# A change to a kernel

A Trainium2 kernel in Tile. Each change is traced through the code before it is run; then its result is given, and at the end why.

## The inputs

From the reference program:

~~~python
kernel_name = 'mk_gps_d1_gnn_r32_6e814c'
~~~

The reference program's inputs, by name, type and shape:

~~~text
x: float32 [3125, 256]
src: int32 [50000]
dst: int32 [50000]
L0_gnn_W: float32 [8, 256, 256]
L0_gnn_att_src: float32 [8, 256]
L0_gnn_att_dst: float32 [8, 256]
L0_gnn_bias_gat: float32 [8, 256]
L0_gnn_gate_weights: float32 [8]
L0_gnn_ln_gamma: float32 [256]
L0_gnn_ln_beta: float32 [256]
L0_gnn_Wo: float32 [256, 256]
L0_gnn_bo: float32 [256]
L0_mix_w_norm1: float32 [256]
L0_mix_w_qkv: float32 [256, 768]
L0_mix_w_out: float32 [256, 256]
L0_mix_b_out: float32 [256]
L0_mix_w_norm2: float32 [256]
L0_ffn_gate_w: float32 [256, 16]
L0_ffn_gate_b: float32 [16]
L0_ffn_w1: float32 [16, 256, 512]
L0_ffn_b1: float32 [16, 512]
L0_ffn_w2: float32 [16, 512, 256]
L0_ffn_b2: float32 [16, 256]
L0_ffn_gamma: float32 [256]
L0_ffn_beta: float32 [256]
~~~

## The kernel

This version passes the check below. Parts that the changes do not touch are left out, as marked.

~~~python
import math
from contextlib import ExitStack
import numpy as np
import concourse.bass as bass
import concourse.tile as tile
from concourse import mybir
from concourse._compat import with_exitstack
F32 = mybir.dt.float32
F16 = mybir.dt.float16
BF16 = mybir.dt.bfloat16
I32 = mybir.dt.int32
U16 = mybir.dt.uint16
AF = mybir.ActivationFunctionType
ALU = mybir.AluOpType
AX = mybir.AxisListType
PSUM = bass.MemoryType.PSUM
DRAM = bass.MemoryType.DRAM
N = 3125
D = 256
H = 8
E = 50000
P = 128
NT = 25
NPAD = NT * P
ROW = 528
F8 = mybir.dt.float8e4
ER, EC = 125, 400
SPAD = 32
SLEN = 51328
NX = 16
FF = 512
CAPX = NT * P
NI = 64
TMID = 1562
FROW = D + 3
EROW = 8 * D + 4
BIGF = 1e30
WS = 64.0
GC = 8
def _windows(sig=4.0, head=256, c_head=8, c_tail=2):
    wins, a = [], 0
    while a < N:
        c, end = (c_head, head) if a < head else (c_tail, N)
        b = a + 1
        while b < end:
            m = E * (math.sqrt((b + 1) / N) - math.sqrt(a / N))
            if m + sig * math.sqrt(m) + (b + 1 - a) > P * c:
                break
            b += 1
        wins.append((a, b - a, c))
        a = b
    return wins
def _groups(wins, most, least=0):
    out = []
    if least:
        wins, out = wins[:-least], [wins[-least:]]
    k = -(-len(wins) // most)
    cut = [len(wins) * i // k for i in range(k + 1)]
    return [wins[i:j] for i, j in zip(cut, cut[1:])] + out
class Plan:
    def __init__(self):
        wins = _windows()
        hg = _groups([w for w in wins if w[2] > 2], 5)
        self.groups = hg + _groups([w for w in wins if w[2] == 2][::-1], 16, 6)
        nodes = np.zeros((P, NT, 4), np.float32)
        p = np.arange(P)
        for t in range(NT):
            n = t * P + p
            nodes[:, t, 0] = np.where(n < N, n, 1e6)
        nodes[:, :, 2] = 1e6
        rows = np.zeros((NT, 3, 2, P), np.float32)
        rows[:, 1] = 1.0
        rows[:, 2, 1] = np.where(np.arange(NPAD).reshape(NT, P) < N, 0.0, 1e5)
        for (n0, nw, c) in wins:
            for j in range(nw):
                t, q = divmod(n0 + j, P)
                rows[t, 2, 1, q] = j
                nodes[q, t, 2] = c * P
            t, q = divmod(n0, P)
            for tt, k in ((t, 1), (t + 1, 0)):
                if tt < NT:
                    rows[tt, 0, k, q] = 1.0
                    rows[tt, 1, k, q] = 0.0
        self.rows = rows
        self.nodes = nodes
        self.jb, self.jb_at, self.jw = [], {}, []
        self.lanes = [len(g) * H for g in self.groups]
        self.kts = []
        for gi, g in enumerate(self.groups):
            lo, hi = min(w[0] for w in g), max(w[0] + w[1] for w in g)
            kts = list(range(lo // P, (hi - 1) // P + 1))
            self.kts.append(kts)
            for kt in kts:
                m = np.zeros((P, P), np.float16)
                mw = np.zeros((P, 16), np.float16)
                for w, (n0, nw, c) in enumerate(g):
                    for j in range(nw):
                        t, q = divmod(n0 + j, P)
                        if t == kt:
                            m[q, w * H:(w + 1) * H] = j + 1
                            mw[q, w] = 1.0
                self.jb_at[gi, kt] = len(self.jb)
                self.jb.append(m)
                self.jw.append(mw)
        self.jb = np.ascontiguousarray(np.stack(self.jb, 1))
        self.jw = np.ascontiguousarray(np.stack(self.jw, 1))
        self.batches = []
        cur, tiles = [], 0
        for gi, g in enumerate(self.groups):
            n = sum(w[2] for w in g)
            if tiles + n > P or gi in (1, len(hg)):
                self.batches.append(cur)
                cur, tiles = [], 0
            cur.append((gi, tiles))
            tiles += n
        self.batches.append(cur)
        nb = len(self.batches)
        self.tcol = np.zeros((P, nb, 2), np.float32)
        self.selt, self.selt_at = [], []
        for b, gs in enumerate(self.batches):
            kts = {}
            for gi, base in gs:
                i = base
                for (n0, nw, c) in self.groups[gi]:
                    kt = n0 // P
                    for cc in range(c):
# ... lines 127 to 130 left out
                        i += 1
            self.selt_at.append([(kt, len(self.selt) + k) for k, kt in enumerate(sorted(kts))])
            self.selt += [kts[kt] for kt in sorted(kts)]
        self.selt = np.ascontiguousarray(np.stack(self.selt, 1))
# ... lines 135 to 140 left out
PLAN = Plan()
CONSTS = {
# ... lines 143 to 151 left out
def bc(ap, n=P):
    return bass.AP(tensor=ap.tensor, offset=ap.offset, ap=[[0, n]] + [list(d) for d in ap.ap])
class Kern:
    def __init__(self, ctx, tc, A, out, dbg=None):
        self.ctx, self.tc, self.nc, self.A, self.out = ctx, tc, tc.nc, A, out
        self.uid = 0
    def pool(self, name, bufs=1, space=None, ctx=None, side=None):
        kw = {} if space is None else {"space": space}
        if side is not None:
            kw["side"] = side
        if space is not DRAM:
            kw["reuse_waits"] = "tile"
        return (ctx or self.ctx).enter_context(self.tc.tile_pool(name=name, bufs=bufs, **kw))
    def t(self, pool, shape, dt, tag, bufs=None):
        self.uid += 1
        kw = {} if bufs is None else {"bufs": bufs}
        return pool.tile(list(shape), dt, tag=tag, name=f"{tag}_{self.uid}", **kw)
    def iotaf(self, pool, shape, pattern, base, mult, tag):
        r = self.t(pool, shape, F32, tag)
        self.nc.gpsimd.iota(r, pattern=pattern, base=base, channel_multiplier=mult,
                            allow_small_or_imprecise_dtypes=True)
        return r
    def rsqrt(self, pool, out, v):
        nc = self.nc
        shp = list(v.shape)
        yi = self.t(pool, shp, I32, "rs_i")
        nc.vector.tensor_scalar(yi, v.bitcast(I32), 1, None, ALU.logical_shift_right)
        y = self.t(pool, shp, F32, "rs_y")
        nc.vector.tensor_scalar(y.bitcast(I32), yi, -1.0, float(0x5F3759DF), ALU.mult, ALU.add)
        t = self.t(pool, shp, F32, "rs_t")
        for i in range(3):
            nc.vector.tensor_mul(t, y, y)
            nc.vector.scalar_tensor_tensor(t, t, -0.5, v, ALU.mult, ALU.mult)
            nc.vector.scalar_tensor_tensor(out if i == 2 else y, t, 1.5, y, ALU.add, ALU.mult)
    def split(self, hi, lo, src):
        nc = self.nc
        nc.scalar.activation(hi, src, AF.Copy)
        nc.vector.tensor_tensor(lo, src, hi, ALU.subtract)
    def three(self, ps, lh, rh, first=True, last=True):
        n = len(lh)
        k = 0
        for (l, r) in zip(lh, rh):
            for (i, j) in ((0, 0), (0, 1), (1, 0)):
                self.nc.tensor.matmul(ps, lhsT=l[i], rhs=r[j], start=(first and k == 0),
                                      stop=(last and k == 3 * n - 1))
                k += 1
    def rows3(self, name, parts, scale):
# ... lines 199 to 202 left out
        for ap, k, mem in parts:
            if mem:
                nc.sync.dma_start(r[:, at:at + k], ap[None, :])
            else:
                nc.vector.tensor_copy(r[:, at:at + k], ap)
            at += k
# ... lines 209 to 218 left out
    def addrow(self, ps, m, row, start, stop, scaled=False):
        one = self.one64 if scaled else self.one3
        self.nc.tensor.matmul(ps, lhsT=one[:, :m], rhs=row, start=start, stop=stop)
    def consts(self):
        nc = self.nc
        cp = self.cp = self.pool("const")
        jp = self.t(cp, [P, P], I32, "jp")
        nc.gpsimd.iota(jp, pattern=[[1, P]], base=0, channel_multiplier=-1)
        self.id16 = self.t(cp, [P, P], F16, "id16")
        nc.vector.tensor_scalar(self.id16, jp, 0.0, None, ALU.is_equal)
        self.id32 = self.t(cp, [P, P], F32, "id32")
        nc.vector.tensor_scalar(self.id32, jp, 0.0, None, ALU.is_equal)
        self.iota = self.t(cp, [P, 1024], F16, "iota")
        nc.gpsimd.iota(self.iota, pattern=[[1, 1024]], base=0, channel_multiplier=0,
                       allow_small_or_imprecise_dtypes=True)
        self.ones32 = self.t(cp, [P, P], F32, "ones32")
        nc.vector.memset(self.ones32, 1.0)
        self.one3 = self.t(cp, [3, P], F16, "one3")
        nc.vector.memset(self.one3, 1.0)
        self.one64 = self.t(cp, [3, P], F16, "one64")
        nc.vector.memset(self.one64, WS)
        self.pcol = self.iotaf(cp, [P, 3], [[0, 3]], 0, 1, "pcol")
        nc.vector.tensor_scalar(self.pcol[:, 1:2], self.pcol[:, 0:1], float(NPAD), None, ALU.add)
        nc.vector.tensor_scalar(self.pcol[:, 2:3], self.pcol[:, 1:2], -1.0, None, ALU.mult)
        self.nodes = self.t(cp, [P, NT, 4], F32, "nodes")
        nc.sync.dma_start(self.nodes, self.A["c_nodes"])
        self.tcol = self.t(cp, list(PLAN.tcol.shape), F32, "tcol")
        nc.sync.dma_start(self.tcol, self.A["c_tcol"])
        self.jw = self.t(cp, list(PLAN.jw.shape), F16, "jw")
        nc.sync.dma_start(self.jw, self.A["c_jw"])
    def gate(self):
        nc, A = self.nc, self.A
        sp = self.sp
        g = self.t(sp, [P, H], F32, "gw")
        nc.sync.dma_start(g, bc(A["L0_gnn_gate_weights"]))
        m = self.t(sp, [P, 1], F32, "gm")
        nc.vector.tensor_reduce(m, g, AX.X, ALU.max)
        nc.vector.tensor_scalar(g, g, m, None, ALU.subtract)
        s = self.t(sp, [P, 1], F32, "gs")
        nc.scalar.activation(g, g, AF.Exp)
        nc.vector.tensor_reduce(s, g, AX.X, ALU.add)
        nc.vector.reciprocal(s, s)
        self.gw = self.t(self.cp, [P, H], F32, "gwn")
        nc.vector.tensor_scalar(self.gw, g, s, None, ALU.mult)
        lane = self.t(sp, [P, P // H, H], F32, "lanem")
        nc.vector.tensor_tensor(lane, self.gw[:, None, :].to_broadcast([P, P // H, H]),
                                self.id32.rearrange("p (a b) -> p a b", b=H), ALU.mult)
        self.glane = self.t(self.cp, [P, 1], F32, "glane")
        nc.vector.tensor_reduce(self.glane, lane.rearrange("p a b -> p (a b)"), AX.X, ALU.add)
        nc.vector.tensor_scalar(self.glane, self.glane, WS, None, ALU.mult)
        bg = self.t(sp, [H, D], F32, "bg")
        nc.sync.dma_start(bg, A["L0_gnn_bias_gat"])
        gh = self.t(sp, [H, 1], F32, "ghh")
        nc.vector.tensor_scalar(gh, self.glane[:H], 1.0 / WS, None, ALU.mult)
        ps = self.t(self.psA, [P, 2 * D], F32, "psA")
        nc.tensor.matmul(ps[:1, :D], lhsT=gh, rhs=bg, start=True, stop=True)
        self.grow = self.rows3("gb", [(ps[:1, :D], D, False)], WS)
    def weights(self):
        nc, A = self.nc, self.A
        sp = self.sw
        att = self.t(sp, [2 * H, D], F32, "att")
        nc.sync.dma_start(att[:H], A["L0_gnn_att_src"])
        nc.sync.dma_start(att[H:], A["L0_gnn_att_dst"])
        pt = self.t(self.psA, [P, 2 * D], F32, "psA")
        for b in range(2):
            nc.tensor.transpose(pt[:, b * 16:(b + 1) * 16], att[:, b * P:(b + 1) * P], self.id32[:16, :16])
        aT = self.t(sp, [P, 2, 2, H], F32, "attT")
        nc.scalar.activation(aT.rearrange("p b s h -> p (b s h)"), pt[:, :32], AF.Copy)
        U = self.t(self.psZ, [P, 2, H, 2], F32, "psZ")
        Wv = A["L0_gnn_W"].rearrange("h (a p) d -> p a h d", p=P)
        for a in range(2):
            nc.sync.dma_start(self.wg[:, a], Wv[:, a])
            for h in range(0, H, 2):
                pw = self.t(self.psA, [P, 2, 2, P], F32, "psA")
                for u in range(2):
                    for b in range(2):
                        nc.tensor.transpose(pw[:, u, b], self.wg[:, a, h + u, b * P:(b + 1) * P], self.id32)
                wT = self.t(sp, [P, 2, 2, P], F32, "wT", bufs=2)
                nc.scalar.activation(wT, pw, AF.Copy)
                for u in range(2):
                    for b in range(2):
                        nc.tensor.matmul(U[:, a, h + u], lhsT=wT[:, u, b], rhs=aT[:, b, :, h + u],
                                         start=(b == 0), stop=(b == 1))
        self.uhl = self.t(self.sp, [P, 2, 2, 2, H], F16, "uhl")
        for a in range(2):
            uv = U[:, a].rearrange("p h s -> p s h")
            nc.vector.tensor_scalar(self.uhl[:, 0, a], uv, WS, None, ALU.mult)
            nc.vector.scalar_tensor_tensor(self.uhl[:, 1, a], uv, WS, self.uhl[:, 0, a], ALU.mult, ALU.subtract)
        self.uhl = self.uhl.rearrange("p k a s h -> p k a (s h)")
    def weights2(self):
        nc, A = self.nc, self.A
        sp, wp, cp = self.sp, self.wp, self.cp
        wn1 = self.t(sp, [P, 2], F32, "wn1")
        nc.sync.dma_start(wn1, A["L0_mix_w_norm1"].rearrange("(a p) -> p a", p=P))
        nc.vector.tensor_scalar(wn1, wn1, WS, None, ALU.mult)
        for a in range(2):
            w = self.t(sp, [P, 768], F32, "wqld", bufs=2)
# ... lines 316 to 329 left out
        self.woT = self.t(wp, [P, 2, D], F32, "woT")
        crow = self.t(self.psS, [P, 512], F32, "psS")
        for a in range(2):
            ps = self.t(self.psA, [P, 2 * D], F32, "psA")
            for b in range(2):
                nc.tensor.transpose(ps[:, b * P:(b + 1) * P], wo[:, b, a * P:(a + 1) * P], self.id32)
            raw = self.t(sp, [P, D], F32, "woraw", bufs=2)
            nc.scalar.activation(raw, ps[:, :D], AF.Copy)
# ... lines 338 to 342 left out
        self.brow = self.rows3("b", [(bo, D, False), (A["L0_mix_b_out"], D, True)], 1.0)
        self.growb = self.rows3("g", [(A["L0_ffn_gate_b"], NX, True)], WS)
        gw = self.t(sp, [P, 2, NX], F32, "fgw")
        nc.sync.dma_start(gw, A["L0_ffn_gate_w"].rearrange("(a p) e -> p a e", p=P))
        nc.vector.tensor_scalar(gw, gw, WS, None, ALU.mult)
        self.fgw = self.t(wp, [P, 2, 2, NX], F16, "fgwhl")
        nc.vector.tensor_copy(self.fgw[:, 0], gw)
        nc.vector.tensor_tensor(self.fgw[:, 1], gw, self.fgw[:, 0], ALU.subtract)
        self.b2 = self.t(wp, [NX, D], F32, "b2")
        nc.sync.dma_start(self.b2, A["L0_ffn_b2"])
# ... lines 353 to 363 left out
    def tables(self):
        dp = self.dp
        self.tab = self.t(dp, [N, ROW], F16, "tab")
        self.xn32 = self.t(dp, [NPAD, D], F32, "xn32")
        self.xTd = self.t(dp, [NT, P, 4 * P], F16, "xTd")
        self.srcp = self.t(dp, [1, SLEN], I32, "srcp")
        self.qT = self.t(dp, [NT, P, D], F32, "qT")
        self.xf = self.t(dp, [N, FROW], F32, "xf")
        self.xb = self.t(dp, [NPAD + P, D], F32, "xb")
        self.we = self.t(dp, [NX, P, 16 * D], F16, "we")
    def table(self):
# ... lines 375 to 378 left out
        CH = 5
        x = self.t(sp, [P, NT, D], F32, "xall")
        rest = N - (NT - 1) * P
        nc.gpsimd.memset(x[:, NT - 1], 0.0)
        for c0 in range(0, NT, CH):
            n = min(CH, NT - 1 - c0)
            (nc.sync if c0 % 2 else nc.scalar).dma_start(
                x[:, c0:c0 + n], A["x"][c0 * P:(c0 + n) * P].rearrange("(c p) d -> p c d", p=P))
        nc.sync.dma_start(x[:rest, NT - 1], A["x"][(NT - 1) * P:N])
        st = self.t(sp, [P, NT, 6], F32, "st")
        mv = self.t(sp, [P, NT, 2], F32, "mv")
        ve = self.t(sp, [P, 2, NT], F32, "ve")
        rs = self.t(sp, [P, 2, NT], F32, "rs")
        nb = self.t(sp, [P, NT], F32, "nb")
        with self.tc.high_priority():
            for t in range(NT):
# ... lines 395 to 397 left out
            self.rsqrt(sp, rs[:, 0], ve[:, 0])
            nc.vector.scalar_tensor_tensor(nb, mv[:, :, 0], -1.0, rs[:, 0], ALU.mult, ALU.mult)
        for c0 in range(0, NT, CH):
            xn = x[:, c0:c0 + CH]
            for i in range(CH):
                t = c0 + i
                if i % 2:
                    nc.scalar.activation(xn[:, i], xn[:, i], AF.Identity, scale=rs[:, 0, t:t + 1], bias=nb[:, t:t + 1])
                else:
                    nc.vector.tensor_scalar(xn[:, i], xn[:, i], rs[:, 0, t:t + 1], nb[:, t:t + 1], ALU.mult, ALU.add)
            tr = self.t(self.xp, [P, CH, ROW], F16, "trow")
            self.split(tr[:, :, 0:D], tr[:, :, D:2 * D], xn)
# ... lines 410 to 418 left out
            for i in range(CH):
                self.three(pa[:, 16 * i:16 * (i + 1)], [(xT[:, i, a], xT[:, i, 2 + a]) for a in range(2)],
                           [(self.uhl[:, 0, a], self.uhl[:, 1, a]) for a in range(2)])
            pv = pa[:, :16 * CH].rearrange("p (c h) -> p c h", c=CH)
            ah, al = (self.asd[:, c0:c0 + CH, k] for k in range(2))
            nc.vector.tensor_scalar(ah, pv, 1.0 / WS, None, ALU.mult)
            nc.vector.scalar_tensor_tensor(al, pv, 1.0 / WS, ah, ALU.mult, ALU.subtract)
            nc.vector.tensor_copy(tr[:, :, 512:528].rearrange("p c (k h) -> p c k h", k=2),
                                  self.asd[:, c0:c0 + CH, :, :H])
            r0, r1 = c0 * P, min(N, (c0 + CH) * P)
            full = (r1 - r0) // P
            nc.sync.dma_start(self.tab[r0:r0 + full * P].rearrange("(c p) d -> p c d", p=P), tr[:, :full])
            if full < CH:
                nc.sync.dma_start(self.tab[r0 + full * P:r1], tr[:rest, full])
            nc.sync.dma_start(self.xTd[c0:c0 + CH].rearrange("c p f -> p c f"), xT.rearrange("p c a b -> p c (a b)"))
        nc.scalar.dma_start(self.xn32.rearrange("(c p) d -> p c d", p=P), x)
        nc.vector.tensor_tensor(ve[:, 1], rs[:, 0], rs[:, 0], ALU.mult)
        nc.vector.tensor_tensor(ve[:, 1], ve[:, 1], mv[:, :, 1], ALU.mult)
        nc.vector.tensor_scalar(ve[:, 1], ve[:, 1], 1e-6, None, ALU.add)
        self.rsqrt(sp, rs[:, 1], ve[:, 1])
        nc.vector.tensor_scalar(self.r1[:, 0], rs[:, 1], 1.0 / WS, None, ALU.mult)
        nc.vector.tensor_scalar(self.r1[:, 1], rs[:, 1], -1.0 / WS, None, ALU.mult)
    def mix1(self, t):
        nc, mx = self.nc, self.mx
# ... lines 443 to 455 left out
        ps = self.t(self.psA, [P, 2 * D], F32, "psA")
# ... lines 457 to 461 left out
        nc.scalar.activation(q2, ps, AF.Relu, scale=r1p)
        nc.scalar.activation(e2, ps, AF.Relu, scale=r1n)
# ... lines 464 to 466 left out
        ps = self.t(self.psA, [P, 2 * D], F32, "psA")
# ... lines 468 to 473 left out
        ps = self.t(self.psA, [P, 2 * D], F32, "psA")
        for a in range(2):
            nc.tensor.transpose(ps[:, a * P:(a + 1) * P], qk[:, 0, a * P:(a + 1) * P], self.id32)
        qT = self.t(mx, [P, D], F32, "m_qT")
        nc.scalar.activation(qT, ps[:, :D], AF.Copy)
        nc.sync.dma_start(self.qT[t], qT)
        if t == NT - 1:
            self.kvb = self.t(self.wp, [P, 2, P + 4], F32, "kvb")
            for a in range(2):
                nc.vector.tensor_tensor(self.kvb[:, a, :P], self.kv[:, a, :P], self.bm[:, :P], ALU.mult)
                nc.vector.tensor_tensor(self.kvb[:, a, P:], self.kv[:, a, P:P + 1].to_broadcast([P, 4]),
                                        self.bm[:, P:], ALU.mult)
    def edge_rows(self):
        nc, A, sp = self.nc, self.A, self.sp
        dv = A["dst"].rearrange("(p q) -> p q", q=EC)
        dd = self.t(sp, [ER, EC + 1], I32, "dd")
        nc.sync.dma_start(dd[:, :EC], dv)
        nc.gpsimd.iota(dd[:, EC:], pattern=[[0, 1]], base=0, channel_multiplier=EC)
        dn = self.t(sp, [ER, 1], I32, "dn")
        nc.vector.memset(dn, 1000000)
        nc.sync.dma_start(dn[:ER - 1], dv[1:, 0:1])
        self.dd, self.dn = dd, dn
        self.wrow = self.t(sp, [NT, 3, 2, P], F32, "wrow")
        nc.scalar.dma_start(self.wrow, A["c_rows"])
    def edges(self):
        nc, A = self.nc, self.A
        sp, cp = self.sp, self.cp
# ... lines 501 to 525 left out
        for t in range(NT):
            o = oa[:, t * P:(t + 1) * P]
            pr = self.t(self.psS, [P, 2 * D], F32, "psS")
            for k in range(2):
                nc.tensor.matmul(pr[:, :EC], lhsT=o, rhs=dh[:, k, :EC], start=(k == 0), stop=(k == 1))
# ... lines 531 to 533 left out
            if t % 5 in (1, 3):
# ... lines 535 to 537 left out
                nc.vector.tensor_scalar(sgn, sgn, float(EC), 0.5, ALU.add, ALU.mult)
            else:
                nc.vector.tensor_scalar(junk, pr[:, :EC], nval[:, t:t + 1], 0.0, ALU.is_lt, ALU.add,
                                        accum_out=c2[:, t:t + 1])
        nc.vector.memset(off[:, 0:1], 0.0)
        nc.vector.memset(off[:, NT + 1:], float(E))
        nc.vector.tensor_tensor(off[:, 1:NT + 1], pc, c2, ALU.add)
        ps = self.t(self.psS, [P, 2 * D], F32, "psS")
        for k in range(3):
            nc.tensor.transpose(ps[:NT, k * P:(k + 1) * P], off[:, k:k + NT], self.id32)
        ro = self.t(sp, [NT, 3 * P], F32, "ro")
        nc.vector.tensor_copy(ro, ps[:NT, :3 * P])
# ... lines 550 to 557 left out
        nc.vector.scalar_tensor_tensor(me[:, 1], ro[:, P + 1:2 * P + 1], 1.0, bs[:, P:], ALU.add, ALU.add)
        ps = self.t(self.psS, [P, 2 * D], F32, "psS")
        for k in range(2):
            nc.tensor.transpose(ps[:, k * NT:(k + 1) * NT], me[:, k], self.id32[:NT, :NT])
        self.mm = self.t(cp, [P, 2, NT], F32, "mm")
        nc.vector.tensor_copy(self.mm.rearrange("p a t -> p (a t)"), ps[:, :2 * NT])
        self.mst, self.mend = self.mm[:, 0], self.mm[:, 1]
        offi = self.t(sp, [P, NT], I32, "offi")
        nc.vector.tensor_copy(offi, off[:, 1:NT + 1])
        ohi = self.t(sp, [P, NT, 2], I32, "ohi")
        nc.vector.tensor_scalar(ohi[:, :, 0], offi, 8, None, ALU.logical_shift_right)
        nc.vector.tensor_scalar(ohi[:, :, 1], offi, 255, None, ALU.bitwise_and)
        self.ohl = self.t(cp, [P, NT, 2], F16, "ohl")
        nc.vector.tensor_copy(self.ohl, ohi)
    def source(self):
        nc, A, sp = self.nc, self.A, self.sp
        z = self.t(sp, [8, 332], I32, "zpad")
        nc.vector.memset(z, 0)
        nc.sync.dma_start(self.srcp[:, SPAD:SPAD + E], A["src"][None, :])
        nc.sync.dma_start(self.srcp[:, 0:SPAD], z[0:1, :SPAD])
        n = SLEN - SPAD - E
        nc.sync.dma_start(self.srcp[:, SPAD + E:SLEN].rearrange("a (p q) -> (a p) q", p=8), z[:, :n // 8])
    def misfits(self):
        nc, sp = self.nc, self.sp
        bad = self.t(sp, [P, NT], F32, "bad")
        nc.vector.tensor_tensor(bad, self.mend, self.nodes[:, :, 2], ALU.is_gt)
        self.badc = self.t(self.cp, [P, 3], F32, "badc")
        nc.vector.memset(self.badc, 0.0)
        nc.vector.tensor_reduce(self.badc[:, 0:1], bad, AX.X, ALU.add)
        uo = self.t(sp, [ER, EC], F16, "unord")
        nc.vector.tensor_tensor(uo[:, :EC - 1], self.dd[:, :EC - 1], self.dd[:, 1:EC], ALU.is_gt)
        nc.vector.tensor_reduce(self.badc[:ER, 1:2], uo[:, :EC - 1], AX.X, ALU.add)
        nc.vector.tensor_tensor(self.badc[:ER, 2:3], self.dd[:, EC - 1:EC], self.dn, ALU.is_gt)
    def scan_rows(self, gi):
        nc = self.nc
        g = PLAN.groups[gi]
        L = PLAN.lanes[gi]
        cap = g[0][2] * P
        mp = self.mp
        kts = PLAN.kts[gi]
        nk = len(kts)
        k0 = PLAN.jb_at[gi, kts[0]]
        head = cap > 256
        hp, nb = (self.mh, 4) if head else (mp, 8)
        jb = self.t(hp, [P, nk, P], F16, "jb", bufs=2)
        nc.sync.dma_start(jb, self.A["c_jb"][:, k0:k0 + nk])
        oh = self.t(hp, [P, nk, cap], F8, "ohr", bufs=nb)
        for i, kt in enumerate(kts):
            a = self.t(hp, [P, cap], F16, "oha", bufs=1)
            nc.vector.tensor_scalar(a, self.iota[:, :cap], self.mst[:, kt:kt + 1], None, ALU.is_ge)
            nc.vector.scalar_tensor_tensor(oh[:, i], self.iota[:, :cap], self.mend[:, kt:kt + 1], a,
                                           ALU.is_lt, ALU.mult, saturate=False)
        js = self.t(hp, [P, cap + 2], F16, "js", bufs=nb)
        nc.vector.memset(js[:, 0:1], -1.0)
        nc.vector.memset(js[:, cap + 1:cap + 2], -1.0)
        for q in range(0, cap, 512):
            n = min(512, cap)
            ps = self.t(self.psS, [P, 512], F32, "psS")
            for i in range(nk):
                nc.tensor.matmul(ps[:L, :n], lhsT=jb[:, i, :L], rhs=oh[:, i, q:q + n],
                                 start=(i == 0), stop=(i == nk - 1))
            nc.scalar.activation(js[:L, 1 + q:1 + q + n], ps[:L, :n], AF.Copy)
        return k0, oh, js
    def merge_batch(self, b):
        nc = self.nc
        mp = self.mp
        gs = PLAN.batches[b]
        jt = self.t(mp, [P, P + 1], F16, "jt", bufs=2)
        nt = 0
        jmax = 0
        for gi, base in gs:
            self.rows[gi] = self.scan_rows(gi)
            js = self.rows[gi][2]
            g = PLAN.groups[gi]
            C = g[0][2]
            W = len(g)
            jmax = max(jmax, max(w[1] for w in g))
            for c in range(C):
                nc.sync.dma_start(jt[base + c:base + C * W:C], js[0:H * W:H, P * c:P * (c + 1) + 1])
            nt = base + C * W
        lst = PLAN.selt_at[b]
        selt = self.t(mp, [P, len(lst), P], F16, "selt", bufs=1)
        nc.sync.dma_start(selt, self.A["c_selt"][:, lst[0][1]:lst[-1][1] + 1])
        ps = self.t(self.psS, [P, 2 * D], F32, "psS")
        for i, (kt, k) in enumerate(lst):
            nc.tensor.matmul(ps[:, :2], lhsT=selt[:, i], rhs=self.ohl[:, kt], start=(i == 0), stop=(i == len(lst) - 1))
        b2 = self.t(mp, [P, 2], F32, "bt2", bufs=1)
        nc.vector.tensor_copy(b2, ps[:, :2])
        nc.vector.scalar_tensor_tensor(b2[:, 0:1], b2[:, 0:1], 256.0, b2[:, 1:2], ALU.mult, ALU.add)
        bti = self.t(mp, [P, 1], I32, "bti", bufs=1)
        nc.vector.tensor_scalar(bti, b2[:, 0:1], self.tcol[:, b, 0:1], float(SLEN - 160), ALU.add, ALU.min)
        gi32 = self.t(mp, [P, 160], I32, "runs", bufs=1)
        nc.gpsimd.indirect_dma_start(out=gi32[:nt], out_offset=None, in_=self.srcp,
                                     in_offset=bass.IndirectOffsetOnAxis(ap=bti[:nt], axis=1))
        gf = self.t(mp, [P, 160], F32, "runf", bufs=1)
        nc.vector.tensor_copy(gf[:nt], gi32[:nt])
        jf = self.t(mp, [P, P], F32, "jf", bufs=1)
        nc.vector.tensor_copy(jf[:nt], jt[:nt, 1:])
        sm = self.t(mp, [P, P], F32, "sm", bufs=1)
        nc.vector.memset(sm, 0.0)
        for j in range(1, jmax + 1):
            mk = self.t(mp, [P, P], U16, "mk", bufs=2)
            nc.vector.tensor_scalar(mk[:nt], jt[:nt, 1:], float(j), None, ALU.is_equal)
            nc.vector.copy_predicated(sm[:nt], mk[:nt], gf[:nt, SPAD - j:SPAD - j + P])
        mk = self.t(mp, [P, P], U16, "mk", bufs=2)
        nc.vector.tensor_tensor(mk[:nt], jt[:nt, 1:], jt[:nt, 0:P], ALU.not_equal)
        sf = self.t(mp, [P, P], F32, "selfn", bufs=1)
        nc.vector.tensor_scalar(sf[:nt], jf[:nt], self.tcol[:nt, b, 1:2], 0.0, ALU.add, ALU.max)
        nc.vector.copy_predicated(sm[:nt], mk[:nt], sf[:nt])
        nc.vector.tensor_scalar(sm[:nt], sm[:nt], float(N - 1), None, ALU.min)
        ps = self.t(self.psS, [P, 512], F32, "psS")
        nc.tensor.transpose(ps[:, :nt], sm[:nt], self.id32[:nt, :nt])
        nc.tensor.transpose(ps[:, P:P + nt], jf[:nt], self.id32[:nt, :nt])
        si = self.t(mp, [P, P], I32, "sidx", bufs=3)
        nc.vector.tensor_copy(si[:, :nt], ps[:, :nt])
        dl = self.t(mp, [P, P], F16, "dl", bufs=3)
        nc.vector.tensor_copy(dl[:, :nt], ps[:, P:P + nt])
        for gi, base in gs:
            self.tiles[gi] = (si, dl, base)
    def gather(self, gi):
        nc = self.nc
        g = PLAN.groups[gi]
        C, W = g[0][2], len(g)
        S = C * W
# ... lines 682 to 684 left out
        for s in range(S):
            if s % GC == 0:
                xg.append(self.t(self.gp, [P, GC, ROW], F16, "xg"))
            ins = nc.gpsimd.indirect_dma_start(
                out=xg[-1][:, s % GC], out_offset=None, in_=self.tab,
# ... lines 690 to 694 left out
        return xg, asc
    def terms(self, out, src):
        self.nc.scalar.activation(out, src, AF.Copy)
    def group(self, gi, xg, asc):
        nc = self.nc
        sc = self.scp
        g = PLAN.groups[gi]
        C, W = g[0][2], len(g)
        S = C * W
        L = PLAN.lanes[gi]
        cap = C * P
        kts = PLAN.kts[gi]
        nk = len(kts)
        k0, oh, js = self.rows.pop(gi)
        si, dl, base = self.tiles[gi]
        nmax = max(w[1] for w in g)
        adb = self.t(sc, [P, nk, 2, L], F16, "adb")
        for i, kt in enumerate(kts):
            nc.vector.tensor_tensor(
                adb[:, i].rearrange("p k (w h) -> p k w h", h=H),
                self.jw[:, k0 + i, :W][:, None, :, None].to_broadcast([P, 2, W, H]),
                self.asd[:, kt, :, H:].unsqueeze(2).to_broadcast([P, 2, W, H]), ALU.mult)
        eb = self.t(sc, [P, cap], F32, "eb")
        fb = self.t(sc, [P, cap], F32, "fb")
        for q in range(0, cap, 512):
            n = min(512, cap)
            ps = self.t(self.psS, [P, 512], F32, "psS")
            for i in range(nk):
                for k in range(2):
                    nc.tensor.matmul(ps[:L, :n], lhsT=adb[:, i, k], rhs=oh[:, i, q:q + n],
                                     start=(i == 0 and k == 0), stop=False)
            for c in range(q // P, (q + n) // P):
                for k in range(2):
                    nc.tensor.matmul(ps[:L, P * c - q:P * (c + 1) - q],
                                     lhsT=asc[:, c, k].rearrange("p w h -> p (w h)"), rhs=self.id16,
                                     start=False, stop=(k == 1 and c == (q + n) // P - 1))
            nc.scalar.activation(fb[:L, q:q + n], ps[:L, :n], AF.Copy, scale=0.2)
            nc.vector.tensor_tensor(eb[:L, q:q + n], ps[:L, :n], fb[:L, q:q + n], ALU.max)
        keep = self.t(sc, [P, cap + 1], F16, "keep")
        nc.vector.tensor_tensor(keep[:L], js[:L, 1:cap + 2], js[:L, 0:cap + 1], ALU.is_equal)
        neg = self.t(sc, [P, cap + 1], BF16, "neg")
        nc.vector.tensor_scalar(neg[:L], keep[:L], -1.0, BIGF, ALU.add, ALU.mult)
        rev = fb[:L, ::-1]
        nc.vector.tensor_tensor_scan(fb[:L], neg[:L, :cap], eb[:L], -BIGF, ALU.add, ALU.max)
        nc.vector.tensor_tensor_scan(rev, neg[:L, 1:][:, ::-1], rev, -BIGF, ALU.add, ALU.max)
        nc.vector.tensor_tensor(eb[:L], eb[:L], fb[:L], ALU.subtract)
        nc.scalar.activation(eb[:L], eb[:L], AF.Exp)
        nc.vector.tensor_tensor_scan(fb[:L], keep[:L, :cap], eb[:L], 0.0, ALU.mult, ALU.add)
        nc.vector.tensor_tensor_scan(rev, keep[:L, 1:][:, ::-1], rev, 0.0, ALU.mult, ALU.max)
        nc.vector.reciprocal(fb[:L], fb[:L])
        nc.vector.scalar_tensor_tensor(eb[:L], eb[:L], self.glane[:L], fb[:L], ALU.mult, ALU.mult)
        al = self.t(sc, [P, C, L, 2], F16, "al")
        for c0 in range(0, C, 4):
            cn = min(4, C - c0)
            ps = self.t(self.psS, [P, 512], F32, "psS")
            for c in range(cn):
                nc.tensor.transpose(ps[:, c * L:(c + 1) * L], eb[:L, P * (c0 + c):P * (c0 + c + 1)],
                                    self.id32[:L, :L])
            pv = ps[:, :cn * L].rearrange("p (c l) -> p c l", c=cn)
            nc.scalar.activation(al[:, c0:c0 + cn, :, 0], pv, AF.Copy)
            nc.vector.tensor_tensor(al[:, c0:c0 + cn, :, 1], pv, al[:, c0:c0 + cn, :, 0], ALU.subtract)
        nq = self.t(sc, [P, S, nmax], F16, "nq")
        nc.vector.tensor_tensor(nq, self.iota[:, None, 1:1 + nmax].to_broadcast([P, S, nmax]),
                                dl[:, base:base + S].unsqueeze(2).to_broadcast([P, S, nmax]), ALU.is_equal)
        nm = self.t(sc, [P, S, nmax], I32, "nm")
        nc.scalar.activation(nm, nq, AF.Copy, scale=-1.0)
        for w, (n0, nw, _) in enumerate(g):
            z = self.t(self.psZ, [P, 2, 256], F32, "psZ")
            nn = nw * H
            for c0 in range(0, C, 2):
                pp = self.t(self.pp, [P, 2, nw, H], I32, "pm")
                nc.vector.tensor_tensor(
                    pp, nm[:, w * C + c0:w * C + c0 + 2, :nw].unsqueeze(3).to_broadcast([P, 2, nw, H]),
                    al.bitcast(I32)[:, c0:c0 + 2, w * H:(w + 1) * H, 0][:, :, None, :].to_broadcast([P, 2, nw, H]),
                    ALU.bitwise_and)
                p16 = pp.bitcast(F16).rearrange("p c n (h k) -> p c (n h) k", k=2)
                for c in range(c0, c0 + 2):
                    s = w * C + c
                    x = xg[s // GC][:, s % GC]
                    for a in range(2):
                        for (xh, ph) in ((0, 0), (0, 1), (1, 0)):
                            nc.tensor.matmul(z[:, a, :nn], lhsT=x[:, xh * D + a * P:xh * D + (a + 1) * P],
                                             rhs=p16[:, c - c0, :, ph],
                                             start=(c == 0 and a == 0 and xh == 0 and ph == 0),
                                             stop=(c == C - 1 and a == 1 and xh == 1))
            lo = n0
            while lo < n0 + nw:
                t = lo // P
                hi = min(n0 + nw, (t + 1) * P)
                if t not in self.zt:
                    self.zt[t] = self.t(self.zp, [P, 2, H, P], F32, "zt")
                    self.zn[t] = 0
                    if t == NT - 1:
                        nc.vector.memset(self.zt[t][:, :, :, N - t * P:], 0.0)
                zt = self.zt[t]
                zv = z[:, :, (lo - n0) * H:(hi - n0) * H].rearrange("p a (n h) -> p a n h", h=H)
                nc.scalar.activation(zt[:, :, :, lo - t * P:hi - t * P].rearrange("p a h n -> p a n h"), zv, AF.Copy)
                self.zn[t] += hi - lo
                if self.zn[t] == min(P, N - t * P):
                    self.project(t)
                lo = hi
            self.beside(-(-self.stages // (W - w)))
    def project(self, t):
        nc = self.nc
        zt = self.zt.pop(t)
        ps = self.t(self.psP, [P, D], F32, "psP")
        for a in range(2):
            for h in range(H):
                nc.tensor.matmul(ps, lhsT=zt[:, a, h], rhs=self.wg[:, a, h], start=(a == 0 and h == 0), stop=False)
        self.addrow(ps, P, self.grow, False, True)
        self.aggregated(t, ps, 1.0 / WS)
    def aggregated(self, t, agg, scale):
        nc = self.nc
        if not self.half:
            self.xx = self.t(self.rq, [P, 2, D], F32, "q_xn")
            self.rr = self.t(self.rq, [P, 2, D], F32, "q_r")
        i = len(self.half)
        nc.sync.dma_start(self.xx[:, i], self.xn32[t * P:(t + 1) * P])
        nc.vector.scalar_tensor_tensor(self.rr[:, i], agg, scale, self.xx[:, i], ALU.mult, ALU.add)
        self.half.append(t)
        if len(self.half) == 2:
            self.flush()
    def flush(self):
        if self.half:
            (self.held if self.tp is None else self.later).append((self.token(self.half, self.xx, self.rr), 13))
            self.half = []
    def beside(self, n=None):
        while (n is None or n > 0) and (self.later or self.active):
            while self.later and len(self.active) < 2:
                self.active.append(self.later.pop(0)[0])
            piece = self.active.pop(0)
            self.stages -= 1
            try:
                next(piece)
                self.active.append(piece)
            except StopIteration:
                pass
# ... lines 832 to 835 left out
    def stats(self, pool, x, k, tag):
        nc = self.nc
        st = self.t(pool, [P, 2, 6], F32, tag + "st")
        mv = self.t(pool, [P, 2, 2], F32, tag + "mv")
        for i in range(k):
            nc.vector.bn_stats(st[:, i], x[:, i])
            nc.vector.bn_aggr(mv[:, i], st[:, i])
        return mv
    def normal(self, pool, out, x, mv, rs, k, tag):
        nc = self.nc
        nb = self.t(pool, [P, 2], F32, tag + "nb")
        nc.vector.scalar_tensor_tensor(nb[:, :k], mv[:, :k, 0], -1.0, rs[:, :k], ALU.mult, ALU.mult)
        for i in range(k):
            nc.scalar.activation(out[:, i], x[:, i], AF.Identity, scale=rs[:, i:i + 1], bias=nb[:, i:i + 1])
    def token(self, ts, xx, r):
        nc, tp = self.nc, self.tp
# ... lines 852 to 864 left out
        for i in range(k):
# ... lines 866 to 869 left out
            nc.vector.tensor_scalar(z[:, i], ps[:, :, P:P + 4], 1e-6, None, ALU.add)
            pss.append(ps)
        nc.vector.reciprocal(z[:, :k], z[:, :k])
        for i in range(k):
            nc.vector.tensor_tensor(at[:, i].rearrange("p (a h d) -> p a h d", a=2, h=4),
                                    pss[i][:, :, :P].rearrange("p a (h d) -> p a h d", h=4),
                                    z[:, i].unsqueeze(3).to_broadcast([P, 2, 4, 32]), ALU.mult)
        yield
        aT = self.turn32(at, k)
        yield
        ps = self.t(self.psA, [P, 2, D], F32, "psA")
# ... lines 881 to 887 left out
        sm = self.t(tp, [P, 2], F32, "k_sm")
# ... lines 889 to 907 left out
        ps = self.t(self.psA, [P, 2, D], F32, "psA")
# ... lines 909 to 934 left out
        ps = self.t(self.psA, [P, 2, D], F32, "psA")
# ... lines 936 to 939 left out
        l = self.t(tp, [P, 2, NX], F32, "k_l")
        nc.scalar.activation(l[:, :k], ps[:, :k, :NX], AF.Copy, scale=1.0 / WS)
        m8 = self.t(tp, [P, 2, 8], F32, "k_m8")
        i8 = self.t(tp, [P, 2, 8], mybir.dt.uint32, "k_i8")
# ... lines 944 to 952 left out
        nc.vector.tensor_scalar(w0, w1, 1.0, None, ALU.add)
        nc.vector.reciprocal(w0, w0)
        nc.vector.tensor_tensor(w1, w1, w0, ALU.mult)
        gx = fx[:, :, D:]
        nc.vector.tensor_copy(gx[:, :k, 0], i2[:, :k, 0])
        nc.vector.tensor_scalar(gx[:, :k, 2], w1, 1.0 / (WS * WS), None, ALU.mult)
        nc.vector.scalar_tensor_tensor(gx[:, :k, 1], w0, 1.0 / (WS * WS), gx[:, :k, 2], ALU.mult, ALU.subtract)
        for i, t in enumerate(ts):
            nc.sync.dma_start(self.xf[t * P:t * P + ms[i]], fx[:ms[i], i])
        at = len(self.order)
        self.order += ts
        o2 = self.one[:, at:at + 2]
        nc.vector.tensor_tensor(o2[:, :k], self.iota[:, None, None, :NX].to_broadcast([P, k, 2, NX]),
                                i2[:, :k].unsqueeze(3).to_broadcast([P, k, 2, NX]), ALU.is_equal)
        os_ = self.t(tp, [P, 2, NX], F16, "k_os")
        nc.vector.tensor_tensor(os_[:, :k], o2[:, :k, 0], o2[:, :k, 1], ALU.add)
# ... lines 969 to 978 left out
        jk = self.t(tp, [P, 2, 2, NX], F32, "k_jk")
        nc.vector.tensor_tensor(jk[:, :k], o2[:, :k], rk[:, :k, None, :].to_broadcast([P, k, 2, NX]), ALU.mult)
        nc.vector.tensor_reduce(self.rank[:, at:at + k], jk[:, :k], AX.X, ALU.add)
        yield
        nc.vector.tensor_tensor(jk[:, :k], o2[:, :k], g2[:, :k].unsqueeze(3).to_broadcast([P, k, 2, NX]), ALU.mult)
        rw = self.t(tp, [P, 2, NX], F32, "k_rw")
        nc.vector.tensor_tensor(rw[:, :k], jk[:, :k, 0], jk[:, :k, 1], ALU.add)
        pb = self.t(self.psA, [P, 2, D], F32, "psA")
        for i in range(k):
            nc.tensor.transpose(pb[:NX, i, :P], rw[:, i], self.id32)
        wT = self.t(tp, [NX, 2, P], F32, "k_wT")
        nc.scalar.activation(wT[:, :k], pb[:NX, :k, :P], AF.Copy)
# ... lines 991 to 995 left out
        for i, t in enumerate(ts):
            nc.sync.dma_start(self.xb[t * P:(t + 1) * P], f[:, i])
    def turn32(self, src, k):
        nc = self.nc
        ps = self.t(self.psA, [P, 2, D], F32, "psA")
        for i in range(k):
            for a in range(2):
                nc.tensor.transpose(ps[:, i, a * P:(a + 1) * P], src[:, i, a * P:(a + 1) * P], self.id32)
        out = self.t(self.tp, [P, 2, 2, P], F32, "kC", bufs=3)
        nc.scalar.activation(out[:, :k].rearrange("p i a b -> p i (a b)"), ps[:, :k], AF.Copy)
        return out
# ... lines 1007 to 1020 left out
        jb = self.t(fp, [P, 2 * no, NX], F32, "f_jb")
# ... lines 1022 to 1074 left out
    def split_expert(self, e):
        nc, A, wp = self.nc, self.A, self.ep
        for k, (name, a) in enumerate((("L0_ffn_w1", 2), ("L0_ffn_w2", 4))):
            w = self.t(wp, [P, 4 * D], F32, "wef")
            nc.sync.dma_start(w.rearrange("p (a f) -> p a f", a=a), A[name][e].rearrange("(a p) f -> p a f", p=P))
            h = self.t(wp, [P, 2, 4 * D], F16, "weh")
            nc.scalar.activation(h[:, 0], w, AF.Copy, scale=WS)
            nc.vector.scalar_tensor_tensor(h[:, 1], w, WS, h[:, 0], ALU.mult, ALU.subtract)
            nc.sync.dma_start(self.we[e].rearrange("p (k m f) -> p k m f", k=2, m=2)[:, :, k], h)
# ... lines 1084 to 1113 left out
    def item_out(self, i, w, hh, gx):
        nc, ip = self.nc, self.ip
        py = self.t(self.psY, [P, D], F32, "psY")
# ... lines 1117 to 1124 left out
        nc.gpsimd.indirect_dma_start(out=self.xb, out_offset=bass.IndirectOffsetOnAxis(
            ap=self.rowi[:, i:i + 1], axis=0), in_=ys, in_offset=None, compute_op=ALU.add)
    def final(self, c0, k):
        nc, lp = self.nc, self.lp
        r0, r1 = c0 * P, min(N, (c0 + k) * P)
        full = (r1 - r0) // P
        rest = r1 - r0 - full * P
        def rows(eng, src, tag, at=0):
            v = self.t(lp, [P, k, D], F32, tag)
            if rest:
                nc.gpsimd.memset(v[:, full], 0.0)
                eng.dma_start(v[:rest, full], src[at + r0 + full * P:at + r1])
            eng.dma_start(v[:, :full], src[at + r0:at + r0 + full * P].rearrange("(c p) d -> p c d", p=P))
            return v
# ... lines 1139 to 1146 left out
        nb = self.t(lp, [P, k], F32, "l_nb")
# ... lines 1148 to 1197 left out
        self.v, self.held, self.tp = {}, [], None
# ... lines 1199 to 1274 left out
    def flag(self):
        nc = self.nc
        with ExitStack() as s:
            pf = self.pool("psF", space=PSUM, ctx=s)
            ps = self.t(pf, [P, 3], F32, "psF")
            nc.tensor.matmul(ps, lhsT=self.ones32, rhs=self.badc, start=True, stop=True)
            f = self.t(self.cp, [P, 1], F32, "flagf")
            nc.vector.tensor_reduce(f, ps, AX.X, ALU.add)
            fi = self.t(self.cp, [P, 1], I32, "flagi")
            nc.vector.tensor_scalar(fi, f, 1.0, None, ALU.min)
        return nc.values_load(fi[0:1, 0:1], min_val=0, max_val=1)
    def general(self):
        nc, tc, A = self.nc, self.tc, self.A
        HALF, CK = NPAD // 2, 400
        agg = self.t(self.dp, [NPAD, D], F32, "agg")
        with ExitStack() as s:
# ... lines 1291 to 1308 left out
            W = self.t(g1, [P, 2, H, D], F32, "g_w")
# ... lines 1310 to 1411 left out
    def run(self):
        self.consts()
        self.dp = self.pool("dram", space=DRAM)
        self.wp = self.pool("wts")
        self.gnn()
        self.ffn()
        rv = self.flag()
        with self.tc.If(rv > 0):
            self.general()
_INS = ["x", "src", "dst", "L0_gnn_W", "L0_gnn_att_src", "L0_gnn_att_dst", "L0_gnn_bias_gat",
# ... lines 1422 to 1426 left out
def body(ctx, tc, A, out):
    Kern(ctx, tc, A, out).run()
def kernel(**inputs):
# ... lines 1430 to 1437 left out
    for name, a in arrays.items():
        A[name] = nc.dram_tensor(name, a.shape, mybir.dt.from_np(a.dtype), kind="ExternalInput").ap()
    out = nc.dram_tensor("out", (N, D), F32, kind="ExternalOutput").ap()
# ... lines 1441 to 1445 left out
~~~

## The check

Each version is built for the chip and then run in the instruction-level simulator with its race detector on. The run must end, and the outputs must be finite and agree with the reference within bounds. A version can fail by a data race, a semaphore race, a deadlock, NaN or inf, wrong values, a read of memory that it has not written, or a refusal by the build. The simulator fills memory that was never written with NaN and refuses most reads of bytes that still belong to an earlier tile. Tile gives a tile its slot at its first write; tiles of one tag take their slots in the order in which the code first writes them, while other ready work may be reordered; a deadlock over slots is found when the kernel is built.

## Change 1, to the kernel above

~~~diff
--- before.py
+++ after.py
@@ -37,18 +37,19 @@
 BIGF = 1e30
 WS = 64.0
 GC = 8
-def _windows(sig=4.0, head=256, c_head=8, c_tail=2):
+CUTS = ((16, 8, 3), (256, 4, 7), (N, 2, 16))
+def _windows(sig=4.0):
     wins, a = [], 0
-    while a < N:
-        c, end = (c_head, head) if a < head else (c_tail, N)
-        b = a + 1
-        while b < end:
-            m = E * (math.sqrt((b + 1) / N) - math.sqrt(a / N))
-            if m + sig * math.sqrt(m) + (b + 1 - a) > P * c:
-                break
-            b += 1
-        wins.append((a, b - a, c))
-        a = b
+    for end, c, _ in CUTS:
+        while a < end:
+            b = a + 1
+            while b < end:
+                m = E * (math.sqrt((b + 1) / N) - math.sqrt(a / N))
+                if m + sig * math.sqrt(m) + (b + 1 - a) > P * c:
+                    break
+                b += 1
+            wins.append((a, b - a, c))
+            a = b
     return wins
 def _groups(wins, most, least=0):
     out = []
@@ -60,8 +61,10 @@
 class Plan:
     def __init__(self):
         wins = _windows()
-        hg = _groups([w for w in wins if w[2] > 2], 5)
-        self.groups = hg + _groups([w for w in wins if w[2] == 2][::-1], 16, 6)
+        hg = []
+        for _, c, most in CUTS[:-1]:
+            hg += _groups([w for w in wins if w[2] == c], most)
+        self.groups = hg + _groups([w for w in wins if w[2] == 2][::-1], CUTS[-1][2], 6)
         nodes = np.zeros((P, NT, 4), np.float32)
         p = np.arange(P)
         for t in range(NT):
@@ -266,6 +269,9 @@
         self.glane = self.t(self.cp, [P, 1], F32, "glane")
         nc.vector.tensor_reduce(self.glane, lane.rearrange("p a b -> p (a b)"), AX.X, ALU.add)
         nc.vector.tensor_scalar(self.glane, self.glane, WS, None, ALU.mult)
+        self.gwl = self.t(self.cp, [P, 8 * H], F32, "gwl")
+        nc.vector.tensor_scalar(self.gwl.rearrange("p (w h) -> p w h", h=H),
+                                self.gw[:, None, :].to_broadcast([P, 8, H]), WS, None, ALU.mult)
         bg = self.t(sp, [H, D], F32, "bg")
         nc.sync.dma_start(bg, A["L0_gnn_bias_gat"])
         gh = self.t(sp, [H, 1], F32, "ghh")
@@ -741,16 +747,26 @@
         nc.scalar.activation(eb[:L], eb[:L], AF.Exp)
         nc.vector.tensor_tensor_scan(fb[:L], keep[:L, :cap], eb[:L], 0.0, ALU.mult, ALU.add)
         nc.vector.tensor_tensor_scan(rev, keep[:L, 1:][:, ::-1], rev, 0.0, ALU.mult, ALU.max)
-        nc.vector.reciprocal(fb[:L], fb[:L])
-        nc.vector.scalar_tensor_tensor(eb[:L], eb[:L], self.glane[:L], fb[:L], ALU.mult, ALU.mult)
+        if C == 2:
+            nc.vector.reciprocal(fb[:L], fb[:L])
+            nc.vector.scalar_tensor_tensor(eb[:L], eb[:L], self.glane[:L], fb[:L], ALU.mult, ALU.mult)
         al = self.t(sc, [P, C, L, 2], F16, "al")
         for c0 in range(0, C, 4):
             cn = min(4, C - c0)
-            ps = self.t(self.psS, [P, 512], F32, "psS")
-            for c in range(cn):
-                nc.tensor.transpose(ps[:, c * L:(c + 1) * L], eb[:L, P * (c0 + c):P * (c0 + c + 1)],
-                                    self.id32[:L, :L])
-            pv = ps[:, :cn * L].rearrange("p (c l) -> p c l", c=cn)
+            pvs = []
+            for src in ((eb,) if C == 2 else (fb, eb)):
+                ps = self.t(self.psS, [P, 512], F32, "psS")
+                for c in range(cn):
+                    nc.tensor.transpose(ps[:, c * L:(c + 1) * L], src[:L, P * (c0 + c):P * (c0 + c + 1)],
+                                        self.id32[:L, :L])
+                pvs.append(ps[:, :cn * L].rearrange("p (c l) -> p c l", c=cn))
+            pv = pvs[-1]
+            if C > 2:
+                rc = self.t(sc, [P, cn, L], F32, "rc")
+                nc.vector.reciprocal(rc, pvs[0])
+                nc.vector.tensor_tensor(rc, rc, pv, ALU.mult)
+                nc.vector.tensor_tensor(rc, rc, self.gwl[:, :L][:, None, :].to_broadcast([P, cn, L]), ALU.mult)
+                pv = rc
             nc.scalar.activation(al[:, c0:c0 + cn, :, 0], pv, AF.Copy)
             nc.vector.tensor_tensor(al[:, c0:c0 + cn, :, 1], pv, al[:, c0:c0 + cn, :, 0], ALU.subtract)
         nq = self.t(sc, [P, S, nmax], F16, "nq")
~~~

### Trace

**Step 1. The hunks, in order.**
- `CUTS` and `_windows`: three capacity classes (8, 4, 2 tiles) replace two. This touches every array that `Plan` builds from the windows.
- `Plan.__init__`: `hg` is formed per class, with at most 3 windows (c=8) or 7 windows (c=4) per group. `len(hg)` still feeds the batch split.
- `gate`: new const tile `gwl` `[P, 64]` F32, written by VectorE from `self.gw`.
- `group`, softmax end: for C > 2 the row-wise reciprocal and `glane` multiply are skipped.
- `group`, transposes: for C > 2 two `psS` tiles are filled (from `fb`, then `eb`), then `rc` `[P, cn, L]` F32 in `sc` takes the quotient. C = 2 keeps its old form.

**Step 2. Windows of the c=8 class.**
E/√N is 50000/55.90 = 894.4, so m = 894.4(√(b+1) − √a), with limit 1024.
- a=0: at b=1, m=1265, break; window (0,1,8).
- a=1: b+1=4 gives 894+120+3=1017, which fits; b+1=5 gives m=1105, break; window (1,3,8).
- a=4: b+1=9 gives 1019, fits; 10 gives m=1039, break; window (4,5,8).
- a=9: b+1=16 gives 894+120+7=1021, fits; then b=16=end; window (9,7,8).

That makes four windows. `_groups(…, 3)` gives k=2 and cuts 0, 2, 4: groups 0 and 1, two windows each, 16 tiles each, L=16.

**Step 3. Windows of the c=4 class.**
The limit is 512. At a=16, b+1=20 gives 422+82+4=508, fits; 21 breaks; window (16,4,4). At a=20, b+1=24 fits and 25 does not; window (20,4,4).

For a lower bound on the count: m+4√m ≤ 512 forces m below about 430, so √ advances by at most 0.48 per window. Crossing from 4 to 16 takes at least 12/0.48 = 25 windows. (A one-node window never has its own size checked, but here the first check at two nodes already fits.) With at most 7 per group, 25 windows need at least four groups. So `hg` has at least six groups: 0 and 1 (c=8), and 2 to 5 or more (c=4).

Near node 256 a window spans about 14 nodes, so `nn = nw * H` is about 112, within the 256 columns of `z`. The tail still starts at a=256 with c=2 and is unchanged.

**Step 4. The batch split.**
`if tiles + n > P or gi in (1, len(hg))`. Group 0 sits alone, and gi=1 opens batch 1. Group 1 has 16 tiles. Groups 2 to 5 have at most 7·4=28 each, so the running sum is at most 16+4·28=128. Is 128 refused? The test is `> P`, so 128 stays. `len(hg)` is at least 6, so no forced cut falls before gi=6. Batch 1 therefore holds groups 1, 2, 3, 4 and 5 at least, whatever the exact window count. `jt` has 128 partitions, so the rows fit.

In the old plan the c=8 windows advanced √ by nearly 1, giving about 17 windows, four groups, and batch 1 = groups 1, 2, 3.

**Step 5. Slots for those five groups.**
`head = cap > 256` is true for cap 1024 and for cap 512. So `hp, nb = (self.mh, 4)`, and both `ohr` and `js` come from `mh` with `bufs=4`. `merge_batch(1)` runs `self.rows[gi] = self.scan_rows(gi)` for every group of the batch. That is five first writes of `ohr` and five of `js` inside one call, with four slots.

Can the first tile be freed in time? `oh` of group 1 is returned and kept in `self.rows[1]`. Its last readers are in `group(1)`: `nc.tensor.matmul(ps[:L, :n], lhsT=adb[:, i, k], rhs=oh[:, i, q:q + n], …)`. Even if group 0's slot is already free, groups 1 to 4 take all four slots, and group 5's `ohr` must wait for the release of group 1's.

**Step 6. Could that reader be moved ahead?**
The operands `adb` and `oh` of that matmul do not need the gathered rows, so data alone might allow it. Its target, however, is a `psS` tile created in `group(1)`. `group(1)` reads `self.tiles[1]`, set only at the end of `merge_batch(1)`, so in the code it comes after that call. Tiles of one tag are first written in code order, so `group(1)`'s `psS` tile is first written after the `psS` tile of `scan_rows(5)`. That one is first written by `matmul(ps[:L, :n], lhsT=jb…, rhs=oh…)`, which needs group 5's `oh`.

The cycle: oh(5) waits for the release of oh(1); that waits for `group(1)`'s score matmul; that waits behind `scan_rows(5)`'s `psS` write; that waits for oh(5).

A second path closes too. `group(1)` adds `asc` into the same `ps`, from a gather indexed by `si`, which is computed from `jt` with all five `js` rows in it. The call order in `gnn` is left out, but no order can put `group(1)` before the end of its own batch. The cycle does not depend on the schedule.

**Step 7. The remaining places.**
- `gwl`: L reaches 7·8=56, and `self.gwl[:, :L]` has 64 columns. It is written in `gate` after `self.gw`, so its bytes exist under that name.
- The transposed layout puts lane l=(w,h) on the free axis, and `gwl` repeats the gate by h, so the scale WS·gw matches what `glane` held per partition.
- `reciprocal(rc, pvs[0])` reads one PSUM input. The following `tensor_tensor(rc, rc, pv)` has one SBUF and one PSUM input. The Trainium skill's PSUM page allows VectorE at most one PSUM tensor input, so this is legal.
- Each `psS` tile of the C > 2 transposes uses at most 4·56=224 of 512 columns, one bank.
- `fb` is divided after both scans have filled `fb[:L, :cap]`, and every transposed column is written.
- `rc` is at most 896 bytes per partition, and `gwl` is 256. The pool total cannot be formed.
- S=28 leaves the last `xg` tile half filled, but the reads use `s % GC` only for s below S, so no unwritten row is read.

**Step 8. Weighing.**
The arithmetic of the moved division appears sound, and its operands are legal. The fault lies in the regrouping: five head-class groups in one batch against `nb = 4`. The slot cycle is certain for any window count consistent with Step 3, and it is met when the kernel is built, before any value is computed. The forecast is a deadlock over the `ohr` slots in `mh`.

Verdict before the run: it deadlocks (chance of passing: 4 in 100).

### Result

The version deadlocked.

~~~text
DeadlockException: Deadlock detected!
Tile js_1490_8675 (needed by I-8676, InstMemset from kernel.py::617) is waiting for a slot of tag 'js' of pool 'merge' (bufs=8); all of that tag's slots are held by js_1000_5920, js_565_3318, js_573_3343, js_580_3366, js_587_3388, js_980_5857, js_987_5879, js_994_5901.
Tile jb_575_3354 (needed by I-3355, InstDMACopy from kernel.py::609) is waiting for a slot of tag 'jb' of pool 'merge' (bufs=2); all of that tag's slots are held by jb_560_3306, jb_567_3328.
Tile ohr_253_1237 (needed by I-1240, InstTensorScalarPtr from kernel.py::614) is waiting for a slot of tag 'ohr' of pool 'mergeh' (bufs=4); all of that tag's slots are held by ohr_214_1117, ohr_237_1182, ohr_243_1205, ohr_248_1221.
Tile oha_255_1241 (needed by I-1242, InstTensorScalarPtr from kernel.py::613) is waiting for a slot of tag 'oha' of pool 'mergeh' (bufs=1); all of that tag's slots are held by oha_254_1238.
Tile adb_387_2040 (needed by I-2041, InstTensorTensor from kernel.py::719) is waiting for a slot of tag 'adb' of pool 'scoreh' (bufs=1); all of that tag's slots are held by adb_327_1605.
Tile js_261_1261 (needed by I-1262, InstMemset from kernel.py::617) is waiting for a slot of tag 'js' of pool 'mergeh' (bufs=4); all of that tag's slots are held by js_239_1186, js_245_1209, js_250_1225, js_256_1244.
Tile selt_589_3398 (needed by I-3399, InstDMACopy from kernel.py::646) is waiting for a slot of tag 'selt' of pool 'merge' (bufs=1); all of that tag's slots are held by selt_263_1271.
Tile sm_596_3424 (needed by I-3425, InstMemset from kernel.py::663) is waiting for a slot of tag 'sm' of pool 'merge' (bufs=1); all of that tag's slots are held by sm_270_1289.
Tile keep_392_2070 (needed by I-2071, InstTensorTensor from kernel.py::740) is waiting for a slot of tag 'keep' of pool 'scoreh' (bufs=1); all of that tag's slots are held by keep_332_1635.
[cut]
~~~

## Trying a fix

Steps 5 and 6 found this fault. In pool mergeh the tags `ohr` and `js` have bufs=4: ohr_253 waits behind ohr_214, ohr_237, ohr_243 and ohr_248, and js_261 likewise. By tile numbers ohr_214 is group 0's and ohr_253 group 4's, so all six head groups need slots; splitting them by capacity saves space.

~~~diff
--- before.py
+++ after.py
@@ -605,8 +605,8 @@
         k0 = PLAN.jb_at[gi, kts[0]]
         head = cap > 256
-        hp, nb = (self.mh, 4) if head else (mp, 8)
+        hp, nb = (self.mh, 2 if cap > 512 else 4) if head else (mp, 8)
         jb = self.t(hp, [P, nk, P], F16, "jb", bufs=2)
         nc.sync.dma_start(jb, self.A["c_jb"][:, k0:k0 + nk])
-        oh = self.t(hp, [P, nk, cap], F8, "ohr", bufs=nb)
+        oh = self.t(hp, [P, nk, cap], F8, f"ohr{cap}", bufs=nb)
         for i, kt in enumerate(kts):
             a = self.t(hp, [P, cap], F16, "oha", bufs=1)
@@ -614,5 +614,5 @@
             nc.vector.scalar_tensor_tensor(oh[:, i], self.iota[:, :cap], self.mend[:, kt:kt + 1], a,
                                            ALU.is_lt, ALU.mult, saturate=False)
-        js = self.t(hp, [P, cap + 2], F16, "js", bufs=nb)
+        js = self.t(hp, [P, cap + 2], F16, f"js{cap}", bufs=nb)
         nc.vector.memset(js[:, 0:1], -1.0)
         nc.vector.memset(js[:, cap + 1:cap + 2], -1.0)
~~~

The c=8 class has two groups and the c=4 class 28 windows in four, so every head group owns its ohr and js slots and none waits. The js bytes stay near four times 2052, and the ohr bytes do not grow on that account. Risks are the change's own tiles gwl and rc, whose pool totals are unseen, and left-out call order or slot counts that assumed four head groups. These leave a moderate doubt. Chance of passing: 77 in 100.

The patched version passed the check.

The run confirms that the slots suffice and that the tiles fit; the patched version was not run on a chip. It cures the fault, adds no order and keeps the whole change. It gives up one shared pair of tags, and the counts 2 and 4 are tied by hand to `CUTS`. "all six head groups need slots" holds for `ohr`; for `js`, the four holders are all batch 1's, so group 0's was already free. "the ohr bytes do not grow on that account" is not right against the version that deadlocked: group 4 spans two node tiles (`oha_254` and `oha_255`), so a slot for cap 512 takes 2·512 bytes, as much as one for cap 1024, and six slots take 6144 bytes per partition where four took 4096.

## Why change 1 failed

A tile waits until a slot of its tag is released, and tiles of one tag are first written in code order. These rules come from the check. Group 0's `ohr` is released only after the score matmuls of `group(0)`. Their `psS` tile is first written after that of `scan_rows(4)`, which needs group 4's `ohr`, and that closes the cycle. In the passing kernel batch 1 was likely groups 1 to 3; with group 0 still unread that made exactly four, which `hp, nb = (self.mh, 4) if head else (mp, 8)` just covered.

On a chip. The build stops while the instructions are being ordered, so no program exists and nothing reaches a chip.

The trace in hindsight. The forecast was right. Step 4, five groups in batch 1 against four slots, decided it. Step 5's "group 5's `ohr` must wait for the release of group 1's" and Step 6's "oh(5) waits for the release of oh(1)" hold, but they do not name the first wait. The order that was built stops one group sooner, at group 4's `ohr`, because group 0's still holds a slot. The shortage within one batch is the one that the message prints for `js`, while Step 8 names only "the `ohr` slots". Step 6's "A second path closes too" does not follow from the reason it gives: the matmuls that add `asc` read neither `oh` nor `js`, so they hold none of those slots. The windows of Steps 2 and 3 recount correctly, and the tile names fit four c=4 groups. The patched version's pass, with two slots for cap 1024 and four for cap 512, agrees with that count. That `merge_batch(1)` precedes `group(0)` lies in left-out code; the tile numbers bear it out, since `adb_327`, group 0's, comes after `js_261`. Step 6 did not need it.

To carry over. When a change regroups work that is scanned in batches, take every tag that the scan fills once per group and keeps until a later stage, count its groups of one batch plus those of an earlier batch still unread, and compare that with its `bufs`.
